# Starting the layer-0 own product one slab earlier, with the scale statistics, the own transposes and the clock-keeping matmuls redistributed over PSUM banks 6 and 7

A Trainium2 kernel in raw Bass, reviewed for correctness before it was run.

## The reference

~~~python
import numpy as np
import jax
import jax.numpy as jnp
def _softmax(x, axis=-1):
    return jax.nn.softmax(x, axis=axis)
def _gelu(x):
    return jax.nn.gelu(x, approximate=True)
def _silu(x):
    return jax.nn.silu(x)
def _sigmoid(x):
    return jax.nn.sigmoid(x)
def _layernorm(x, axis=-1, eps=1e-05):
    m = jnp.mean(x, axis=axis, keepdims=True)
    v = jnp.var(x, axis=axis, keepdims=True)
    return (x - m) / jnp.sqrt(v + eps)
def _scatter_add(tgt, idx, src, axis=0):
    return tgt.at[idx].add(src)
def _segment_sum(src, seg, n):
    return jax.ops.segment_sum(src, seg, n)
kernel_name = 'mk_gnn_resnorm_d2_gnn_r32_d7d7f8'
def setup_inputs(seed: int=0):
    np.random.seed(seed)
    _w = jnp.asarray
    def _rec_inputs():
        import jax
        import jax.numpy as jnp
        _gk = jax.random.key(seed)
        x = -0.0002117 + 1 * jax.random.normal(jax.random.fold_in(_gk, 1), (3125, 256), jnp.float32)
        src = jax.random.randint(jax.random.fold_in(_gk, 2), (50000,), 0, 3125, jnp.int32)
        dst = jax.random.randint(jax.random.fold_in(_gk, 3), (50000,), 0, 3125, jnp.int32)
        _o = jnp.argsort(dst, stable=True)
        src = src[_o]
        dst = dst[_o]
        return (x, src, dst)
    x, src, dst = _rec_inputs()
    def _L0_gnn_setup():
        import jax, jax.numpy as jnp
        import numpy as np
        N = 3125
        E = 100000
        IN_DIM = 256
        def _edge_vals(rows):
            deg = jnp.zeros((N,), dtype=jnp.float32).at[rows].add(1.0)
            deg = jnp.where(deg == 0, 1.0, deg)
            return 1.0 / deg[rows]
        def _layer(x, rows, cols, vals, W, b):
            neigh = jax.ops.segment_sum(vals[:, None] * x[cols], rows, num_segments=N)
            cat = jnp.concatenate([x, neigh], axis=1)
            return jax.nn.relu(cat @ W.T + b)
        key = jax.random.key(seed)
        k1, k2, k3, k4, k5 = jax.random.split(key, 5)
        features = jax.random.normal(k1, (N, IN_DIM), dtype=jnp.float32)
        rows = jax.random.randint(k2, (E,), 0, N, dtype=jnp.int64)
        cols = jax.random.randint(k3, (E,), 0, N, dtype=jnp.int64)
        s0 = 1.0 / np.sqrt(2 * IN_DIM)
        W0 = jax.random.normal(k4, (256, 2 * IN_DIM), dtype=jnp.float32) * s0
        b0 = jnp.zeros((256,), dtype=jnp.float32)
        s1 = 1.0 / np.sqrt(2 * 256)
        W1 = jax.random.normal(k5, (256, 2 * 256), dtype=jnp.float32) * s1
        b1 = jnp.zeros((256,), dtype=jnp.float32)
        return {'features': features, 'rows': rows, 'cols': cols, 'W0': W0, 'b0': b0, 'W1': W1, 'b1': b1}
    _L0_gnn_all = _L0_gnn_setup()
    _L0_gnn_in = {k: v for k, v in _L0_gnn_all.items() if k in ('W0', 'b0', 'W1', 'b1')}
    del _L0_gnn_all
    def _L1_gnn_setup():
        import jax, jax.numpy as jnp
        import numpy as np
        N = 3125
        E = 50000
        IN_FEATS = 256
        OUT_FEATS = 256
        MAXK = 32
        def _maxk(x, k):
            _, idx = jax.lax.top_k(x, k)
            rows = jnp.arange(x.shape[0])[:, None]
            mask = jnp.zeros_like(x).at[rows, idx].set(1.0)
            return x * mask
        key = jax.random.key(seed)
        k1, k2, k3, k4, k5 = jax.random.split(key, 5)
        feat = jax.random.normal(k1, (N, IN_FEATS), dtype=jnp.float32)
        W_self = jax.random.normal(k2, (IN_FEATS, OUT_FEATS), dtype=jnp.float32) * (1.0 / np.sqrt(IN_FEATS))
        W_neigh = jax.random.normal(k3, (IN_FEATS, OUT_FEATS), dtype=jnp.float32) * (1.0 / np.sqrt(IN_FEATS))
        src = jax.random.randint(k4, (E,), 0, N, dtype=jnp.int64)
        dst = jax.random.randint(k5, (E,), 0, N, dtype=jnp.int64)
        return {'feat': feat, 'W_self': W_self, 'W_neigh': W_neigh, 'src': src, 'dst': dst}
    _L1_gnn_all = _L1_gnn_setup()
    _L1_gnn_in = {k: v for k, v in _L1_gnn_all.items() if k in ('W_self', 'W_neigh')}
    del _L1_gnn_all
    return {'x': x, 'src': src, 'dst': dst, 'L0_gnn_W0': _L0_gnn_in['W0'], 'L0_gnn_b0': _L0_gnn_in['b0'], 'L0_gnn_W1': _L0_gnn_in['W1'], 'L0_gnn_b1': _L0_gnn_in['b1'], 'L1_gnn_W_self': _L1_gnn_in['W_self'], 'L1_gnn_W_neigh': _L1_gnn_in['W_neigh']}
def reference(x, src, dst, L0_gnn_W0, L0_gnn_b0, L0_gnn_W1, L0_gnn_b1, L1_gnn_W_self, L1_gnn_W_neigh):
    import jax
    import jax.numpy as jnp
    def _L0_gnn_ref(features, rows, cols, W0, b0, W1, b1):
        import jax, jax.numpy as jnp
        import numpy as np
        N = 3125
        E = 100000
        IN_DIM = 256
        def _edge_vals(rows):
            deg = jnp.zeros((N,), dtype=jnp.float32).at[rows].add(1.0)
            deg = jnp.where(deg == 0, 1.0, deg)
            return 1.0 / deg[rows]
        def _layer(x, rows, cols, vals, W, b):
            neigh = jax.ops.segment_sum(vals[:, None] * x[cols], rows, num_segments=N)
            cat = jnp.concatenate([x, neigh], axis=1)
            return jax.nn.relu(cat @ W.T + b)
        vals = _edge_vals(rows)
        x = _layer(features, rows, cols, vals, W0, b0)
        x = _layer(x, rows, cols, vals, W1, b1)
        return x
    def _L1_gnn_ref(feat, W_self, W_neigh, src, dst):
        import jax, jax.numpy as jnp
        import numpy as np
        N = 3125
        E = 50000
        IN_FEATS = 256
        OUT_FEATS = 256
        MAXK = 32
        def _maxk(x, k):
            _, idx = jax.lax.top_k(x, k)
            rows = jnp.arange(x.shape[0])[:, None]
            mask = jnp.zeros_like(x).at[rows, idx].set(1.0)
            return x * mask
        n = feat.shape[0]
        h_self = feat @ W_self
        h_neigh = feat @ W_neigh
        h_sparse = _maxk(h_neigh, MAXK)
        msg = h_sparse[src]
        summed = jax.ops.segment_sum(msg, dst, num_segments=n)
        deg = jax.ops.segment_sum(jnp.ones((src.shape[0],), dtype=feat.dtype), dst, num_segments=n)
        neigh = summed / jnp.maximum(deg, 1.0)[:, None]
        return h_self + neigh
    x = _layernorm(x + _L0_gnn_ref(x, src, dst, L0_gnn_W0, L0_gnn_b0, L0_gnn_W1, L0_gnn_b1), axis=-1)
    x = _layernorm(x + _L1_gnn_ref(x, L1_gnn_W_self, L1_gnn_W_neigh, src, dst), axis=-1)
    return x
_drawn_inputs = setup_inputs
def setup_inputs(seed=0):
    import zlib
    import numpy as np
    out = dict(_drawn_inputs(seed))
    spreads = {'L0_gnn_b0': (0.0, 0.1), 'L0_gnn_b1': (0.0, 0.1)}
    factors = {}
    for name, (base, spread) in spreads.items():
        noise = np.random.default_rng([zlib.crc32(name.encode()), seed]).standard_normal(out[name].shape)
        drawn = base * np.exp(spread * noise) if base else spread * noise
        out[name] = jnp.asarray(drawn.astype(out[name].dtype))
    for name, factor in factors.items():
        out[name] = (out[name] * factor).astype(out[name].dtype)
    return out
~~~

## The kernel before

This version passed the check below.

Parts that the change does not touch are left out, as marked.

~~~python
from contextlib import ExitStack
import concourse.bass as bass
from concourse import mybir
N, E, F = 3125, 50000, 256
P = 125
NT = N // P
CH = E // P
PARTS = ((0, 112), (112, P))
BOTH = 16 * len(PARTS)
SLAB = N + 3
G = 4
W = 25
WT = P // W
NW = N // W
QW = 5
QKEY = NT * QW
QN = N // QW
QJ = 2
QS = P
SETS = [(0, 7), (7, 13), (13, 19), (19, 25)]
FILLS = len(SETS)
EW = 5 * P
EWP = EW + 3
XC = [0, 7, 13, 19, 25]
PICKS = [(0, 125), (125, QN)]
TWOS = (8, 12, 16, 20)
OWN = {t: [] for t in range(4)}
for _t in range(4, NT):
    _n = sum(map(len, OWN.values()))
    OWN[_t] = [_n, _n + 1] if _t in TWOS else [_n]
PACK = 128
KEEP = {0: 4, 1: 2, 2: 2, 3: 2}
KEY = NT * W
B0W = 13
EQ, EG = 4, CH // 4
YS = 2.0 ** 10
NSC = 8
NST = 16
PC = P + 1
REG = NT * PC
HELD = 8
CR = 6
ZG = 5
MAXK = 32
TINY = 2.0 ** -16
EPS = 1e-5
NEG = -3.0e38
ROUND = 12582912.0
TG = [4, 8, 5, 8]
TG0 = [0, 4, 12, 17]
DG = [(0, 9), (9, 17), (17, 25)]
F32, F16, I32, U16 = mybir.dt.float32, mybir.dt.float16, mybir.dt.int32, mybir.dt.uint16
ALU = mybir.AluOpType
ACT = mybir.ActivationFunctionType
X = mybir.AxisListType.X
ds = bass.ds
def gnn(nc, x, src, dst, w0, b0, w1, b1, wself, wneigh, out):
    ctx = ExitStack()
    with ctx:
        sem_names = set()
        def sem(name):
            assert name not in sem_names
            sem_names.add(name)
            return ctx.enter_context(nc.semaphore(name))
# ... lines 65 to 81 left out
        ones16 = keep("ones16", [P, 1], F16)
        scales = keep("scales", [128, 2 * NSC], F32)
        unscale = keep("unscale", [128, 8], F32)
        rdeg = [keep(f"rdeg{l}", [P, NT], F32) for l in range(2)]
# ... lines 86 to 88 left out
        epsy = keep("epsy", [P, 1], F32)
        xs32 = xs[:, :, :].bitcast(F32)
        shared_at = keep.at
        bld = Arena(shared_at, nc.sbuf_usable_end)
# ... lines 93 to 106 left out
        xstage = bld("xstage", [P, F], F32)
        own = bld("own", [P, 2, 2 * F], F32)
        x_junk = own[:, :, :].bitcast(F16).rearrange("p a f -> p (a f)")
        slab = [bld(f"slab{i}", [P, SLAB], F16) for i in range(2)]
        slab3 = [t[:, 0:N].rearrange("p (b d) -> p b d", d=P) for t in slab]
# ... lines 112 to 117 left out
        w_parts = [held[3 + l]("w_parts%d" % l, [128, 2, 2, 2 * F], F16) for l in range(2)]
        onesf = held[5]("onesf", [1, 128], F32)
        identf = held[5]("identf", [128, 128], F32)
        bcol = held[5]("bcol", [128, 2], F32)
        stat = held[5]("stat", [128, NST], F32)
        stat_r = held[5]("stat_r", [NST, 2], F32)
        sv = held[5]("sv", [1, 2, NST], F32)
        sparse_sum = held[5]("sparse_sum", [1, 1], F32)
        bound = held[5]("bound", [1, NSC], F32)
        bound2 = held[5]("bound2", [1, NSC], F32)
        svi = held[5]("svi", [1, 8], I32)
        sbits = held[5]("sbits", [1, 8], I32)
# ... lines 130 to 200 left out
        c_dram = nc.dram_tensor("c_dram", (NT, P, N), F16).ap()
        wparts_dram = nc.dram_tensor("wparts_dram", (2, 128, 8 * F), F16).ap()
        own_dram = nc.dram_tensor("own_dram", (NT, P, F), F32).ap()
        own1_dram = nc.dram_tensor("own1_dram", (NT, P, F), F32).ap()
        z_dram = nc.dram_tensor("z_dram", (NT, P, F), F32).ap()
        x_t = x.rearrange("(t p) f -> t p f", p=P)
        out_t = out.rearrange("(t p) f -> t p f", p=P)
        pair = [ctx.enter_context(nc.psum_tensor(f"pair{i}", [128, 8, 128], F32)) for i in range(2)]
        both = [t[:, :, :].rearrange("p (b w) c -> p b (w c)", b=2) for t in pair]
        bank = [pair[i // 2][:, 4 * (i % 2):4 * (i % 2) + 4, :].rearrange("p w c -> p (w c)") for i in range(4)]
        bank += [ctx.enter_context(nc.psum_tensor(f"bank{i}", [128, 512], F32)) for i in range(4, 8)]
# ... lines 212 to 272 left out
        def _(sp):
            def load_edges(j, e, first, more):
                by_row = e.rearrange("(p c) -> p c", c=EQ * P)
                sp.dma_start(edges_i[:, j, 0:EQ * P], by_row).then_inc(first, 16)
                sp.dma_start(edges_i[0:EG - 1, j, EQ * P:EW], by_row[1:EG, 0:P]).then_inc(more, 16)
                sp.dma_start(edges_i[EG - 1:EG, j, EQ * P:EW], by_row[0:1, 0:P]).then_inc(more, 16)
# ... lines 279 to 294 left out
            def store_own(t):
                sp.wait_ge(own_copied, t + 2)
                sp.dma_start(own_dram[t], own[:, t % 2, 0:F]).then_inc(own_stored[t % 2], 16)
            for t in range(NT - 1):
                for o in OWN[t]:
# ... lines 300 to 388 left out
        def _(pool):
# ... lines 390 to 399 left out
            nc.gpsimd.memset(shift128[:, :], float(PACK)).then_inc(const_ready, 1)
            nc.gpsimd.memset(identf[:, :], 0.0).then_inc(pool_step, 1)
            nc.gpsimd.memset(ident16[:, :], 0.0).then_inc(pool_step, 1)
            pool.wait_ge(pool_step, 2)
            nc.gpsimd.memset(identx[:, :], 0.0).then_inc(pool_step, 1)
            pool.wait_ge(pool_step, 3)
            for m, n in ((identf, 128), (ident16, PC), (identx, P)):
                nc.gpsimd.affine_select(out=m[:, :], in_=m[:, :], compare_op=ALU.not_equal, fill=1.0, base=0,
                                        pattern=[[-1, n]], channel_multiplier=1).then_inc(const_ready, 1)
            nc.gpsimd.memset(stat[:, :], 0.0).then_inc(const_ready, 1)
            nc.gpsimd.iota(iota128[:, :], [[1, 128]], base=0, channel_multiplier=0,
                           allow_small_or_imprecise_dtypes=True).then_inc(const_ready, 1)
# ... lines 412 to 414 left out
            for i in range(2):
                nc.gpsimd.memset(slab[i][:, N:SLAB], 0.0).then_inc(const_ready, 1)
            nc.gpsimd.memset(onesf[:, :], 1.0).then_inc(const_ready, 1)
            nc.gpsimd.memset(onesq[:, :], 1.0).then_inc(const_ready, 1)
            nc.gpsimd.iota(iota16[:, :], [[1, KEY]], base=0, channel_multiplier=0,
# ... lines 420 to 430 left out
            for c in range(2):
                w_eye = ws_nat[:, c, c * 128:(c + 1) * 128]
                nc.gpsimd.tensor_tensor(w_eye, w_eye, identf[:, :], ALU.add).then_inc(eye_added, 1)
            steps = [3]
            def step(ins):
# ... lines 436 to 438 left out
            def split_a0(t):
                pool.wait_ge(own_copied, t + 2)
                a0 = own[:, t % 2, F:2 * F]
                nc.gpsimd.tensor_copy(xs[:, t, 0:F], a0).then_inc(a0_hi, 1)
# ... lines 443 to 477 left out
        NCONST = 23
        @block.vector
        def _(dve):
# ... lines 481 to 543 left out
            for l in range(2):
                for h in range(2):
                    at = 6 + 2 * l + h
                    v.tensor_reduce(stat[:, at:at + 1], w_nat[:, l, h, :], X, ALU.add, apply_absolute_value=True).then_inc(w_sums, 1)
            unpack(0)
            dve.wait_ge(const_ready, NCONST)
# ... lines 550 to 566 left out
            def general_table():
# ... lines 568 to 580 left out
                v.engine_nop().then_inc(edge_keys, 2)
                step(v.tensor_reduce(wlim[:, 1, :], hi_f[:, 1], X, ALU.max))
                step(v.tensor_reduce(wlim[:, 0, :], hi_f[:, 1], X, ALU.min))
                for j in range(2):
                    for g in range(EQ):
                        last = v.tensor_scalar(wdiag[:, j, g, :], identf[0:EG, 0:EG], wlim[:, j, g:g + 1], None, ALU.mult)
                last.then_inc(diag_ready, 1)
                dve.wait_ge(keys_t, 1)
# ... lines 589 to 597 left out
                step(v.tensor_tensor(cover4[:, :], cover2[:, :], inc_f[:, :], ALU.mult))
                step(v.tensor_reduce(lim[:, 0:1], cover3[:, :], X, ALU.max))
                step(v.tensor_reduce(lim[:, 1:2], cover4[:, :], X, ALU.max))
                step(v.tensor_scalar(lim[:, 2:3], lim[:, 0:1], -1.0, float(CH), ALU.mult, ALU.add))
                step(v.tensor_tensor(lim[:, 3:4], lim[:, 1:2], lim[:, 2:3], ALU.subtract))
                step(v.tensor_scalar(lim[:, 4:5], lim[:, 3:4], 1.0 / G, (G - 1.0) / G + 0.5 / G - 0.5, ALU.mult, ALU.add))
                step(v.tensor_scalar(lim[:, 5:6], lim[:, 4:5], ROUND, -ROUND, ALU.add, ALU.add))
                v.tensor_scalar(lim[:, 6:7], lim[:, 5:6], 1.0, None, ALU.max).then_inc(win_lims, 1)
                dve.wait_ge(rows_t, 1)
                step(v.memset(rows[:, :, :], 0.0))
# ... lines 608 to 610 left out
                step(v.tensor_tensor_scan(rows[:, 1, 1:NW + 1], rows[:, 3, 0:NW], rows[:, 2, 0:NW], 0.0, ALU.mult, ALU.add))
                v.tensor_copy(table[:, :, :], rows[:, 0:2, :]).then_inc(table_ready, 1)
            def largest_x(c):
                dve.wait_ge(x_loaded[c], BOTH)
                v.tensor_reduce(stat[0:P, c:c + 1], xs32[:, XC[c]:XC[c + 1], :].rearrange("p t f -> p (t f)"), X, ALU.max,
                                apply_absolute_value=True).then_inc(stat_ready, 1)
            def largest_w():
                dve.wait_ge(b_loaded, 16)
                v.tensor_reduce(stat[:, 14:16], bcol[:, :].rearrange("p (h o) -> p h o", o=1), X, ALU.max,
                                apply_absolute_value=True).then_inc(stat_ready, 1)
                dve.wait_ge(wn_loaded, 16)
                v.tensor_reduce(stat[:, 12:14], wn_nat[:, :, :], X, ALU.max, apply_absolute_value=True
                                ).then_inc(stat_ready, 1)
                dve.wait_ge(eye_added, 2)
                v.tensor_reduce(stat[:, 10:12], ws_nat[:, :, :], X, ALU.max, apply_absolute_value=True
                                ).then_inc(stat_ready, 1)
            def bound_rows():
                dve.wait_ge(stat_psum, 1)
                v.tensor_reduce(stat_r[:, 0:1], bank[6][0:NST, 0:128], X, ALU.max).then_inc(stat_red, 1)
                v.tensor_reduce(stat_r[:, 1:2], bank[6][0:NST, 0:128], X, ALU.add).then_inc(stat_red, 1)
            def bounds():
                count = [0]
                def step(ins):
                    count[0] += 1
                    ins.then_inc(bound_step, 1)
                    dve.wait_ge(bound_step, count[0])
                dve.wait_ge(stat_row, 1)
                step(v.tensor_copy(sv[:, :, :], bank[6][0:1, 0:2 * NST].rearrange("p (a b) -> p a b", a=2)))
                step(v.tensor_scalar(sv[:, 0, 0:3].bitcast(I32), sv[:, 0, 0:3].bitcast(I32), 0.5, float((127 << 22) + (16 << 23)),
                                     ALU.mult, ALU.add))
                step(v.tensor_tensor(bound[:, :], sv[:, 0, 0::2], sv[:, 0, 1::2], ALU.max))
                step(v.tensor_tensor(bound[:, 0:1], bound[:, 0:1], bound[:, 1:2], ALU.max))
                step(v.scalar_tensor_tensor(bound[:, 1:2], bound[:, 0:1], bound[:, 3:4], bound[:, 7:8], ALU.mult, ALU.add))
                step(v.tensor_tensor(bound[:, 7:8], bound[:, 1:2], bound[:, 4:5], ALU.mult))
                step(v.tensor_tensor(sparse_sum[:, :], sv[:, 1, 12:13], sv[:, 1, 13:14], ALU.add))
                step(v.tensor_scalar(bound[:, 2:3], sparse_sum[:, :], 1.01 * F ** 0.5, None, ALU.mult))
                step(v.tensor_scalar(bound[:, 5:6], bound[:, 5:6], 1.0, None, ALU.add))
                step(v.tensor_scalar(bound2[:, :], bound[:, :], 1e-13, None, ALU.max))
                step(v.tensor_scalar(svi[:, 0:NSC], bound2[:, :].bitcast(I32), 0x7F800000, None, ALU.bitwise_and))
                step(v.tensor_scalar(sbits[:, 0:NSC], svi[:, 0:NSC], -1.0, float(268 << 23), ALU.mult, ALU.add))
                step(v.tensor_copy(srow[:, 0:NSC], sbits[:, 0:NSC].bitcast(F32)))
                v.tensor_scalar(srow[:, NSC:2 * NSC], svi[:, 0:NSC].bitcast(F32), 2.0 ** -14, None, ALU.mult).then_inc(scale_row, 1)
            def scales_out():
                dve.wait_ge(scale_psum, 1)
                v.tensor_copy(scales[:, :], bank[6][:, 32:32 + 2 * NSC]).then_inc(scale_ready, 1)
                dve.wait_ge(scale_ready, 1)
                v.tensor_tensor(unscale[:, 0:2], scales[:, NSC:NSC + 2], scales[:, NSC + 3:NSC + 5], ALU.mult
                                ).then_inc(unscale_ready, 1)
                v.tensor_scalar(unscale[:, 2:4], scales[:, NSC + 5:NSC + 7], 1.0 / YS, None, ALU.mult
                                ).then_inc(unscale_ready, 1)
                dve.wait_ge(unscale_ready, 2)
                v.tensor_tensor(unscale[:, 4:6], unscale[:, 0:2], scales[:, 1:NSC:6], ALU.mult).then_inc(unscale_ready, 1)
                v.tensor_tensor(unscale[:, 6:7], unscale[:, 3:4], scales[:, 2:3], ALU.mult).then_inc(unscale_ready, 1)
            def w_low(i):
                dve.wait_ge(w_hi, i + 1)
                hi, lo, w, by = halves(i)
                v.scalar_tensor_tensor(lo, w, by, hi, ALU.mult, ALU.subtract).then_inc(w_split, 1)
            def tr_copy(t, g):
                dve.wait_ge(tr_done, 4 * t + g + 1)
                v.tensor_copy(ct[:, TG0[g]:TG0[g] + TG[g], t, :], tr16[1][0:P, 0:TG[g], 0:PC]).then_inc(tr_free[1], 1)
            def general_hots(w):
                first = dve.value_load(table[0:1, 0, ds(w, 1)], min_val=0, max_val=CH)
                g0 = dve.value_load(table[0:1, 1, ds(w, 1)], min_val=0, max_val=NW * CH)
                g1 = dve.value_load(table[0:1, 1, ds(w + 1, 1)], min_val=0, max_val=NW * CH)
                off = woff[:, ds(w, 1)]
                with dve.Fori(g0, g1) as j:
                    chunk = nc.s_assert_within((j - g0) * G + first, 0, CH,
                                               skip_runtime_bounds_check_because="groups cover whole chunks up to the padding")
                    for k in range(G):
# ... lines 680 to 739 left out
            with dve.If(total < E):
# ... lines 741 to 751 left out
                with dve.Fori(1, NT) as t:
                    for u in range(WT):
                        general_hots(t * WT + u)
                        if u == 1:
                            v.tensor_copy(xstage[:, :], xs32[:, ds(t - 1, 1), :].rearrange("p o f -> p (o f)")).then_inc(own_staged, 1)
                first_trees()
            def invert(T):
# ... lines 759 to 779 left out
            for T in range(NT):
# ... lines 781 to 783 left out
                v.scalar_tensor_tensor(part[T % 2][:, F:2 * F], t2[T % 2][:, :], 0.0, part[T % 2][:, 0:F],
                                       ALU.max, ALU.subtract).then_inc(lo_ready, 1)
                if T + 1 < NT:
                    invert(T + 1)
# ... lines 788 to 816 left out
            for T in range(NT):
# ... lines 818 to 827 left out
                dve.wait_ge(t2_ready, NT + T + 1)
                v.scalar_tensor_tensor(t[:, :], t[:, :], 0.0, x_in[b][:, :], ALU.max, ALU.add).then_inc(x_read, 1)
                if K >= 0:
                    largest(K, 1)
# ... lines 832 to 867 left out
        def _(act):
# ... lines 869 to 887 left out
            def weights_out(l, h):
                act.wait_ge(wt_psum, 2 * l + h + 1)
                b = bank[6 + h]
                a.activation(w_t[l][:, :, h * 128:(h + 1) * 128],
                             b[:, :].rearrange("p (c o) -> p c o", c=4), ACT.Copy).then_inc(wt_copied, 1)
            def slots_out(k):
                lo, hi = PICKS[k]
# ... lines 895 to 904 left out
            def square_x(c):
# ... lines 906 to 908 left out
                n = (XC[c + 1] - XC[c]) * F
                a.activation(x_junk[:, 0:n], xs32[:, XC[c]:XC[c + 1], :].rearrange("p t f -> p (t f)"), ACT.Square, scale=TINY,
                             accum_out=stat[0:P, c:c + 1]).then_inc(squared, 1)
            def quick_copy(t, f):
                act.wait_ge(win_done, FILLS * t + f + 1)
                if f == 0 and t > 1:
                    act.wait_ge(slab_stored[t % 2], BOTH * (t // 2))
                lo, hi = SETS[f]
# ... lines 917 to 949 left out
            def tr_copy(t, g):
                act.wait_ge(tr_done, 4 * t + g + 1)
                a.activation(ct[:, TG0[g]:TG0[g] + TG[g], ds(t, 1), :].rearrange("p b o s -> p (b o) s"),
                             tr16[g % 2][0:P, 0:TG[g], 0:PC], ACT.Copy).then_inc(tr_free[g % 2], 1)
            def own_t(t):
                act.wait_ge(own_tp, t + 1)
                a.activation(x_t32[:, :, :], xp, ACT.Copy).then_inc(own_tcopied, 1)
            def own_copy(t, par, m):
                act.wait_ge(own_done, t + 1)
                act.wait_ge(own_stored[par], 16 * m + 16)
                act.wait_ge(a0_split, t + 1)
                a.activation(own[:, par, :], bank[6][0:P, :], ACT.Copy, scale=scales[0:P, 1:2]).then_inc(own_copied, 1)
            def ready_for_own():
                act.wait_ge(unscale_ready, 4)
                act.sem_inc(own_copied, 1)
                for i in range(2):
                    act.sem_inc(own_stored[i], 16)
            def w_high(i):
                act.wait_ge(eye_added, 2)
                hi, _, w, by = halves(i)
                a.activation(hi, w, ACT.Copy, scale=by).then_inc(w_hi, 1)
            def quick_copies():
                quick_copy(0, FILLS - 1)
                square_x(2)
                for t in range(1, NT):
                    if t == HELD:
                        act.wait_ge(w_stored, 32)
                    own = OWN[t]
                    quick_copy(t, 0)
                    if t == 4:
                        ready_for_own()
                    tr_copy(t - 1, 0)
                    quick_copy(t, 1)
                    if own:
                        own_copy(own[0], own[0] % 2, own[0] // 2)
                    if own and own[0] + 1 < NT:
                        own_t(own[0] + 1)
                    if 3 < t < 6:
                        w_high(2 * t - 8)
                    quick_copy(t, 2)
                    tr_copy(t - 1, 2)
                    if 3 < t < 6:
                        w_high(2 * t - 7)
                    quick_copy(t, 3)
                    if t == 3:
                        own_t(0)
                    if len(own) > 1:
                        own_copy(own[1], own[1] % 2, own[1] // 2)
                        if own[1] + 1 < NT:
                            own_t(own[1] + 1)
                for g in (0, 2):
                    tr_copy(NT - 1, g)
            def copies():
                for u in range(WT):
                    win_copy(0, 0, u)
                ready_for_own()
                for i in range(4):
                    w_high(i)
                for m0, m1 in ((0, HELD // 2), (HELD // 2, NT // 2)):
                    if m0:
                        act.wait_ge(w_stored, 32)
                    with act.Fori(m0, m1) as m:
                        t = m * 2 + 1
                        for par, tt in ((1, t), (0, t + 1)):
                            for u in range(WT):
# ... lines 1015 to 1017 left out
                                if u == 1:
                                    own_t(tt - 1)
                                if u == 4:
                                    own_copy(tt - 1, 1 - par, m)
                for g in range(4):
                    tr_copy(NT - 1, g)
# ... lines 1024 to 1027 left out
            with act.If(total < E):
# ... lines 1029 to 1031 left out
                copies()
                own_t(NT - 1)
                own_copy(NT - 1, 0, NT // 2)
            def tr_out(i):
                act.wait_ge(tp_done, i + 1)
# ... lines 1037 to 1123 left out
            for T in range(NT):
                act.wait_ge(var3, T + 1)
                a.activation(sd[T % 2][:, 0:1], mv[T % 2][:, 1:2], ACT.Sqrt, bias=epsb[:, :]).then_inc(sd3, 1)
        @block.tensor
        def _(pe):
            mm = nc.tensor.matmul
            def keep_clock(b, n):
                for _i in range(n):
                    mm(b[:, :], warm[:, 0:128], warm[:, 128:640], start=True, stop=True, skip_group_check=True)
            pe.wait_ge(warm_ready, 1)
            keep_clock(bank[3], 14)
            for g in range(EQ):
                pe.wait_ge(before_ready, g + 1)
                for out, lo, hi in ((bank[0], 0, 4 * P), (bank[1], 4 * P, QN)):
                    last = mm(out[0:EG, 0:hi - lo], ones_h[:, :], before[:, g, lo:hi], start=g == 0, stop=g == EQ - 1,
                              skip_group_check=True)
                    if g == EQ - 1:
                        last.then_inc(firsts_b, 1)
            def weights_t(l, h):
                for c in range(4):
                    last = nc.tensor.transpose(bank[6 + h][:, c * 128:(c + 1) * 128],
                                               w_nat[:, l, h, c * 128:(c + 1) * 128], identf[:, :])
                last.then_inc(wt_psum, 1)
            keep_clock(bank[3], 8)
            pe.wait_ge(w_loaded, 32)
            pe.wait_ge(const_ready, 7)
# ... lines 1150 to 1152 left out
            pe.wait_ge(const_ready, 5)
            keep_clock(bank[3], 4)
            for k, (lo, hi) in enumerate(PICKS):
                for blk in range(2):
                    out = both[1][:, blk, 0:hi - lo] if k else bank[4][:, blk * hi:(blk + 1) * hi]
                    mm(out, ones_row[:, :], minus_row[:, lo:hi], start=True, stop=False, skip_group_check=True)
                    for g in range(EQ):
                        if k == 0 and blk == 0:
                            pe.wait_ge(pick_ready, g + 1)
                            pe.wait_ge(pieces_ready, 2)
                        at = (g + blk) * P
                        for n, m in enumerate((quint, piece[:, 0], piece[:, 1])):
                            last = mm(out, m[:, at:at + 128], pick[:, g, lo:hi],
                                      start=False, stop=g == EQ - 1 and n == 2, skip_group_check=True)
                        if k:
                            keep_clock(bank[7], 1)
                last.then_inc(picked, 1)
                if k == 0:
                    pe.wait_ge(wt_copied, 2)
            def fill(t, f):
                n = FILLS * t + f
# ... lines 1174 to 1182 left out
                for u in range(SETS[f][1] - SETS[f][0]):
                    last = mm(pair[f % 2][:, u, 0:QKEY], hots[f][:, u, 0, :], hots[f][:, u, 1, 1:QKEY + 1], start=True, stop=True,
                              skip_group_check=True)
                last.then_inc(win_done, 1)
            pe.wait_ge(wt_copied, 2)
            for f in range(FILLS):
                fill(0, f)
                if f < FILLS - 1:
                    keep_clock(bank[7], KEEP[0])
            for h in range(2):
                weights_t(1, h)
            pe.wait_ge(count_ready, 2)
            pe.wait_ge(const_ready, NCONST)
            for k in range(2):
                last = mm(bank[5][0:1, 0:1], hits[:, k:k + 1], onesq[:, 0:1], start=k == 0, stop=k == 1)
            last.then_inc(counted, 1)
            def general_table():
                pe.wait_ge(edge_keys, 2)
                for j, (m, b) in enumerate(((srcp, bank[0]), (key, bank[1]))):
                    for g in range(EQ):
                        last = nc.tensor.transpose(b[0:P, g * EG:(g + 1) * EG], m[:, g, :], identf[0:EG, 0:EG])
                last.then_inc(keys_t, 1)
                pe.wait_ge(diag_ready, 1)
                for j in range(2):
                    for g in range(EQ):
                        last = mm(bank[2 + j][0:P, g * EG:(g + 1) * EG], onesq[0:EG, :], wdiag[:, j, g, :],
                                  start=True, stop=True)
                last.then_inc(lims_b, 1)
                pe.wait_ge(win_lims, 1)
                mm(bank[4][0:1, 0:P], lim[:, 2:3], identf[0:P, 0:P], start=True, stop=True)
                mm(bank[4][0:1, 128:128 + P], lim[:, 6:7], identf[0:P, 0:P], start=True, stop=True).then_inc(rows_t, 1)
                pe.wait_ge(table_ready, 1)
            def bounds_t():
                pe.wait_ge(squared, 3)
                pe.wait_ge(stat_ready, 4)
                pe.wait_ge(w_sums, 4)
                pe.wait_ge(wt_copied, 4)
                nc.tensor.transpose(bank[6][0:NST, 0:128], stat[:, :], identf[:, :]).then_inc(stat_psum, 1)
            def bounds_row():
                pe.wait_ge(stat_red, 2)
                mm(bank[6][0:1, 0:NST], stat_r[:, 0:1], identf[0:NST, 0:NST], start=True, stop=True)
                mm(bank[6][0:1, NST:2 * NST], stat_r[:, 1:2], identf[0:NST, 0:NST], start=True, stop=True).then_inc(stat_row, 1)
            def scales_b():
                pe.wait_ge(scale_row, 1)
                mm(bank[6][:, 32:32 + 2 * NSC], onesf[:, :], srow[:, :], start=True, stop=True).then_inc(scale_psum, 1)
            pe.wait_ge(matched_ready, 1)
            pe.sem_inc(jobs_done, G)
            def job(q, k, start, stop):
                pe_kw = dict(start=start, stop=stop, skip_group_check=True)
                mm(bank[2 * q][0:P, 0:B0W * W], src_hot[k][:, 0:P], key_hot[k][:, 0:B0W * W], **pe_kw)
                mm(bank[2 * q + 1][0:P, 0:(NT - B0W) * W], src_hot[k][:, 0:P], key_hot[k][:, B0W * W:KEY], **pe_kw
                   ).then_inc(jobs_done, 1)
            def window(t, par, u):
                w = t * WT + u
                q = (par + u) % 2
                g0 = pe.value_load(table[0:1, 1, ds(w, 1)], min_val=0, max_val=NW * CH)
                g1 = pe.value_load(table[0:1, 1, ds(w + 1, 1)], min_val=0, max_val=NW * CH)
                pe.wait_ge(win_free, w + 1)
                for k in range(G):
                    pe.wait_ge(hot_ready, g0 * G + k + 1)
                    job(q, k, k == 0, False)
                with pe.If(g0 + 1 < g1):
                    with pe.Fori(g0 + 1, g1) as j:
                        for k in range(G):
                            pe.wait_ge(hot_ready, j * G + k + 1)
                            job(q, k, False, False)
            def transposes(t, par, g):
                pe.wait_ge(slab_ready, t + 1)
                pe.wait_ge(tr_free[g % 2], 2 * t + g // 2 + 1)
                for i in range(TG[g]):
                    last = nc.tensor.transpose(tr16[g % 2][:, i, 0:P],
                                               slab[par][:, (TG0[g] + i) * P:(TG0[g] + i) * P + 128], ident16[:, 0:P])
                last.then_inc(tr_done, 1)
            def in_parts(out, lhs, w, halves=(0, 1)):
                for h in halves:
                    for k, (pt, q) in enumerate(((0, 0), (0, 1), (1, 0))):
                        last = mm(out, lhs(2 * pt + h), w[:, h, q, :], start=h == 0 and k == 0, stop=h == 1 and k == 2,
                                  skip_group_check=True)
                return last
            def turn(out, parts, done):
                for c in range(4):
                    last = mm(out[:, c, :], parts[:, c * 128:(c + 1) * 128], ident16[:, 0:P], start=True, stop=True)
                last.then_inc(done, 1)
            def own_transposes(t, rows_):
                for h in range(2):
                    last = nc.tensor.transpose(xp[:, h, :], rows_[:, h * 128:(h + 1) * 128], identx[:, :])
                last.then_inc(own_tp, 1)
            def own_staged_transposes(t):
                pe.wait_ge(own_staged, t + 1)
                own_transposes(t, xstage)
            def own_product(t, h):
                if h == 0:
                    pe.wait_ge(own_tcopied, t + 1)
                    pe.wait_ge(own_copied, t + 1)
                    pe.wait_ge(wt_copied, 2)
                last = mm(bank[6][0:P, :].rearrange("p (a f) -> p a f", a=2), x_t32[:, h, :], w0_t[:, h::2, :], start=h == 0, stop=h == 1,
                          skip_group_check=True)
                if h == 1:
                    last.then_inc(own_done, 1)
            def windows():
                for u in range(WT):
                    window(0, 0, u)
                pe.wait_ge(tr_cleared, 4)
                with pe.Fori(0, NT // 2) as m:
                    t = m * 2 + 1
                    for par, tt in ((1, t), (0, t + 1)):
                        for u in range(WT):
                            window(tt, par, u)
                            if u < 4:
                                transposes(tt - 1, 1 - par, u)
                            if u == 1:
                                own_staged_transposes(tt - 1)
                            if u >= 3:
                                own_product(tt - 1, u - 3)
            def fills():
                pe.wait_ge(tr_cleared, 2)
                pe.wait_ge(wt_copied, 4)
                for t in range(1, NT):
                    par = (t - 1) % 2
                    own = OWN[t]
                    fill(t, 0)
                    if t == 2:
                        bounds_t()
                    if t in KEEP:
                        keep_clock(bank[7], KEEP[t])
                    if own:
                        own_product(own[0], 0)
                    transposes(t - 1, par, 0)
                    fill(t, 1)
                    if t == 3:
                        scales_b()
                    if t in KEEP:
                        keep_clock(bank[7], KEEP[t])
                    if own:
                        own_product(own[0], 1)
                    transposes(t - 1, par, 1)
                    if own and own[0] + 1 < NT:
                        own_transposes(own[0] + 1, xs32[:, own[0] + 1, :])
                    fill(t, 2)
                    if t == 2:
                        bounds_row()
                    if t in KEEP:
                        keep_clock(bank[7], KEEP[t])
                    transposes(t - 1, par, 2)
                    if len(own) > 1:
                        own_product(own[1], 0)
                    fill(t, 3)
                    if t in KEEP:
                        keep_clock(bank[7], KEEP[t])
                    if len(own) > 1:
                        own_product(own[1], 1)
                        if own[1] + 1 < NT:
                            own_transposes(own[1] + 1, xs32[:, own[1] + 1, :])
                    transposes(t - 1, par, 3)
                    if t == 3:
                        own_transposes(0, xs32[:, 0, :])
                for g in range(4):
                    transposes(NT - 1, 0, g)
            def block_of(T, t):
                return region[T][:, t * PC:t * PC + (128 if t < NT - 1 else P)]
            def aggregate(l, T, t0, t1):
                k = l * NT + T
                if t0 == 0 and k > 2:
                    pe.wait_ge(t2_ready, k - 2)
                for t in range(t0, t1):
                    lhs = block_of(T, t)
                    ins = mm(agg[k % 3][0:lhs.shape[1], :], lhs, parts[l][:, t, :], start=t == 0, stop=t == NT - 1,
                             skip_group_check=True)
                if t1 == NT:
                    ins.then_inc(agg_done, 1)
            def turn_h(T):
                pe.wait_ge(lo_ready, T + 1)
                if T > 1:
                    pe.wait_ge(tp_copied, T - 1)
# ... lines 1357 to 1370 left out
            def degrees(T):
                pe.wait_ge(deg_split, T + 1)
                if T:
                    pe.wait_ge(deg_ready, T)
                mm(bank[7][0:P, T:T + 1], deg16[T % 2][:, 0, 0:P], ones16[:, :], start=True, stop=False, skip_group_check=True)
                mm(bank[7][0:P, T:T + 1], deg16[T % 2][:, 1, 0:P], ones16[:, :], start=False, stop=True, skip_group_check=True
                   ).then_inc(deg_done, 1)
            def layer_start():
# ... lines 1379 to 1392 left out
            with pe.If(total < E):
# ... lines 1394 to 1399 left out
                transposes(NT - 1, 0, 0)
                own_transposes(NT - 1, xs32[:, NT - 1, :])
                transposes(NT - 1, 0, 1)
                transposes(NT - 1, 0, 2)
                transposes(NT - 1, 0, 3)
                own_product(NT - 1, 0)
                own_product(NT - 1, 1)
                layer_start()
            degrees(0)
# ... lines 1409 to 1478 left out
_INS = ["x", "src", "dst", "L0_gnn_W0", "L0_gnn_b0", "L0_gnn_W1", "L0_gnn_b1", "L1_gnn_W_self", "L1_gnn_W_neigh"]
def kernel(**inputs):
# ... lines 1481 to 1486 left out
    for name in _INS:
        a = _np.ascontiguousarray(inputs[name])
        arrays[f"in_{name}_dram"] = a
        args.append(nc.dram_tensor(f"in_{name}_dram", a.shape, _mybir.dt.from_np(a.dtype), kind="ExternalInput").ap())
    out = nc.dram_tensor("out_dram", (N, F), _mybir.dt.float32, kind="ExternalOutput").ap()
# ... lines 1492 to 1495 left out
~~~

## The change

The own-row product of layer 0 now starts at slab 3 instead of slab 4, so only three slabs (8, 13, 18) have to carry two products. The first product runs before the scales are known, because the scale is applied only when ACT evacuates it in `own_copy`. To free bank 6 for that product, the statistics transpose, their row and the broadcast scales move to columns 256 to 431 of bank 7, beside the transposed x. The clock-keeping matmuls move to bank 6 and stop after slab 2.

~~~diff
--- before.py
+++ after.py
@@ -22,15 +22,15 @@
 EW = 5 * P
 EWP = EW + 3
 XC = [0, 7, 13, 19, 25]
 PICKS = [(0, 125), (125, QN)]
-TWOS = (8, 12, 16, 20)
-OWN = {t: [] for t in range(4)}
-for _t in range(4, NT):
+TWOS = (8, 13, 18)
+OWN = {t: [] for t in range(3)}
+for _t in range(3, NT):
     _n = sum(map(len, OWN.values()))
     OWN[_t] = [_n, _n + 1] if _t in TWOS else [_n]
 PACK = 128
-KEEP = {0: 4, 1: 2, 2: 2, 3: 2}
+KEEP = {0: 4, 1: 2, 2: 2}
 KEY = NT * W
 B0W = 13
 EQ, EG = 4, CH // 4
 YS = 2.0 ** 10
@@ -625,18 +625,18 @@
                 v.tensor_reduce(stat[:, 10:12], ws_nat[:, :, :], X, ALU.max, apply_absolute_value=True
                                 ).then_inc(stat_ready, 1)
             def bound_rows():
                 dve.wait_ge(stat_psum, 1)
-                v.tensor_reduce(stat_r[:, 0:1], bank[6][0:NST, 0:128], X, ALU.max).then_inc(stat_red, 1)
-                v.tensor_reduce(stat_r[:, 1:2], bank[6][0:NST, 0:128], X, ALU.add).then_inc(stat_red, 1)
+                v.tensor_reduce(stat_r[:, 0:1], bank[7][0:NST, 256:384], X, ALU.max).then_inc(stat_red, 1)
+                v.tensor_reduce(stat_r[:, 1:2], bank[7][0:NST, 256:384], X, ALU.add).then_inc(stat_red, 1)
             def bounds():
                 count = [0]
                 def step(ins):
                     count[0] += 1
                     ins.then_inc(bound_step, 1)
                     dve.wait_ge(bound_step, count[0])
                 dve.wait_ge(stat_row, 1)
-                step(v.tensor_copy(sv[:, :, :], bank[6][0:1, 0:2 * NST].rearrange("p (a b) -> p a b", a=2)))
+                step(v.tensor_copy(sv[:, :, :], bank[7][0:1, 384:384 + 2 * NST].rearrange("p (a b) -> p a b", a=2)))
                 step(v.tensor_scalar(sv[:, 0, 0:3].bitcast(I32), sv[:, 0, 0:3].bitcast(I32), 0.5, float((127 << 22) + (16 << 23)),
                                      ALU.mult, ALU.add))
                 step(v.tensor_tensor(bound[:, :], sv[:, 0, 0::2], sv[:, 0, 1::2], ALU.max))
                 step(v.tensor_tensor(bound[:, 0:1], bound[:, 0:1], bound[:, 1:2], ALU.max))
@@ -651,9 +651,9 @@
                 step(v.tensor_copy(srow[:, 0:NSC], sbits[:, 0:NSC].bitcast(F32)))
                 v.tensor_scalar(srow[:, NSC:2 * NSC], svi[:, 0:NSC].bitcast(F32), 2.0 ** -14, None, ALU.mult).then_inc(scale_row, 1)
             def scales_out():
                 dve.wait_ge(scale_psum, 1)
-                v.tensor_copy(scales[:, :], bank[6][:, 32:32 + 2 * NSC]).then_inc(scale_ready, 1)
+                v.tensor_copy(scales[:, :], bank[7][:, 416:416 + 2 * NSC]).then_inc(scale_ready, 1)
                 dve.wait_ge(scale_ready, 1)
                 v.tensor_tensor(unscale[:, 0:2], scales[:, NSC:NSC + 2], scales[:, NSC + 3:NSC + 5], ALU.mult
                                 ).then_inc(unscale_ready, 1)
                 v.tensor_scalar(unscale[:, 2:4], scales[:, NSC + 5:NSC + 7], 1.0 / YS, None, ALU.mult
@@ -975,13 +975,11 @@
                     if t == HELD:
                         act.wait_ge(w_stored, 32)
                     own = OWN[t]
                     quick_copy(t, 0)
-                    if t == 4:
-                        ready_for_own()
                     tr_copy(t - 1, 0)
                     quick_copy(t, 1)
-                    if own:
+                    if own and t > 3:
                         own_copy(own[0], own[0] % 2, own[0] // 2)
                     if own and own[0] + 1 < NT:
                         own_t(own[0] + 1)
                     if 3 < t < 6:
@@ -989,11 +987,14 @@
                     quick_copy(t, 2)
                     tr_copy(t - 1, 2)
                     if 3 < t < 6:
                         w_high(2 * t - 7)
+                    if t == 2:
+                        own_t(0)
                     quick_copy(t, 3)
                     if t == 3:
-                        own_t(0)
+                        ready_for_own()
+                        own_copy(0, 0, 0)
                     if len(own) > 1:
                         own_copy(own[1], own[1] % 2, own[1] // 2)
                         if own[1] + 1 < NT:
                             own_t(own[1] + 1)
@@ -1216,16 +1217,16 @@
                 pe.wait_ge(squared, 3)
                 pe.wait_ge(stat_ready, 4)
                 pe.wait_ge(w_sums, 4)
                 pe.wait_ge(wt_copied, 4)
-                nc.tensor.transpose(bank[6][0:NST, 0:128], stat[:, :], identf[:, :]).then_inc(stat_psum, 1)
+                nc.tensor.transpose(bank[7][0:NST, 256:384], stat[:, :], identf[:, :]).then_inc(stat_psum, 1)
             def bounds_row():
                 pe.wait_ge(stat_red, 2)
-                mm(bank[6][0:1, 0:NST], stat_r[:, 0:1], identf[0:NST, 0:NST], start=True, stop=True)
-                mm(bank[6][0:1, NST:2 * NST], stat_r[:, 1:2], identf[0:NST, 0:NST], start=True, stop=True).then_inc(stat_row, 1)
+                mm(bank[7][0:1, 384:384 + NST], stat_r[:, 0:1], identf[0:NST, 0:NST], start=True, stop=True)
+                mm(bank[7][0:1, 384 + NST:384 + 2 * NST], stat_r[:, 1:2], identf[0:NST, 0:NST], start=True, stop=True).then_inc(stat_row, 1)
             def scales_b():
                 pe.wait_ge(scale_row, 1)
-                mm(bank[6][:, 32:32 + 2 * NSC], onesf[:, :], srow[:, :], start=True, stop=True).then_inc(scale_psum, 1)
+                mm(bank[7][:, 416:416 + 2 * NSC], onesf[:, :], srow[:, :], start=True, stop=True).then_inc(scale_psum, 1)
             pe.wait_ge(matched_ready, 1)
             pe.sem_inc(jobs_done, G)
             def job(q, k, start, stop):
                 pe_kw = dict(start=start, stop=stop, skip_group_check=True)
@@ -1269,13 +1270,14 @@
                 last.then_inc(own_tp, 1)
             def own_staged_transposes(t):
                 pe.wait_ge(own_staged, t + 1)
                 own_transposes(t, xstage)
-            def own_product(t, h):
+            def own_product(t, h, first=False):
                 if h == 0:
                     pe.wait_ge(own_tcopied, t + 1)
-                    pe.wait_ge(own_copied, t + 1)
-                    pe.wait_ge(wt_copied, 2)
+                    if not first:
+                        pe.wait_ge(own_copied, t + 1)
+                    pe.wait_ge(wt_copied, 4)
                 last = mm(bank[6][0:P, :].rearrange("p (a f) -> p a f", a=2), x_t32[:, h, :], w0_t[:, h::2, :], start=h == 0, stop=h == 1,
                           skip_group_check=True)
                 if h == 1:
                     last.then_inc(own_done, 1)
@@ -1303,40 +1305,39 @@
                     fill(t, 0)
                     if t == 2:
                         bounds_t()
                     if t in KEEP:
-                        keep_clock(bank[7], KEEP[t])
+                        keep_clock(bank[6], KEEP[t])
                     if own:
-                        own_product(own[0], 0)
+                        own_product(own[0], 0, own[0] == 0)
                     transposes(t - 1, par, 0)
                     fill(t, 1)
                     if t == 3:
                         scales_b()
                     if t in KEEP:
-                        keep_clock(bank[7], KEEP[t])
+                        keep_clock(bank[6], KEEP[t])
                     if own:
                         own_product(own[0], 1)
                     transposes(t - 1, par, 1)
                     if own and own[0] + 1 < NT:
                         own_transposes(own[0] + 1, xs32[:, own[0] + 1, :])
                     fill(t, 2)
                     if t == 2:
+                        own_transposes(0, xs32[:, 0, :])
                         bounds_row()
                     if t in KEEP:
-                        keep_clock(bank[7], KEEP[t])
+                        keep_clock(bank[6], KEEP[t])
                     transposes(t - 1, par, 2)
                     if len(own) > 1:
                         own_product(own[1], 0)
                     fill(t, 3)
                     if t in KEEP:
-                        keep_clock(bank[7], KEEP[t])
+                        keep_clock(bank[6], KEEP[t])
                     if len(own) > 1:
                         own_product(own[1], 1)
                         if own[1] + 1 < NT:
                             own_transposes(own[1] + 1, xs32[:, own[1] + 1, :])
                     transposes(t - 1, par, 3)
-                    if t == 3:
-                        own_transposes(0, xs32[:, 0, :])
                 for g in range(4):
                     transposes(NT - 1, 0, g)
             def block_of(T, t):
                 return region[T][:, t * PC:t * PC + (128 if t < NT - 1 else P)]
~~~

## The check

The check is the build for the chip, then a run in the instruction-level simulator with its race detector on. The run must end, and the outputs must be finite and agree with the reference within bounds. The ways it can end:

A. it passes
B. a data race: two accesses to the same memory (SBUF, PSUM or DRAM) that nothing orders, a PSUM bank conflict among them
C. a semaphore race: a wait that different increments can meet, or an increment or clear that is not ordered with a wait and can change what the wait sees
D. deadlock or hang: instructions wait on each other for ever, whether the build finds the cycle, the simulator stops, or the run times out
E. NaN or inf turns up in an output or on the way
F. wrong values: finite, but they differ from the reference by more than the check allows
G. a read of memory that was never written or still holds another tile's data, or an access out of bounds
H. the build refuses the kernel: no space, an operand or instruction that the hardware rules do not allow, or a check of the builder such as low-precision accumulation
I. the chip stops the program with an error

## The review, before the run

**Schedule counts.** `OWN` now runs over t = 3..24, which is 22 slots plus 3 doubles, so 25 products. The sequence is 3:[0], 7:[4], 8:[5,6], 13:[11,12], 18:[17,18], 24:[24]. Every tile appears once and tile 24 stays at t = 24. Safe.

**`own_copied`.** `ready_for_own` adds 1 and `own_copy(0)` adds 1, both at the end of ACT's t = 3. `own_product(1, 0)` on PE at t = 4 waits for 2. The `first` call skips the wait for 1, and ACT has no earlier read of a product to protect. `own_stored[0] >= 16` is met by the `sem_inc`. Safe.

**Deadlock.** Of the own-product semaphores, PE at t = 3 needs only `own_tcopied >= 1`. That comes from `own_t(0)` in ACT's t = 2, after `tr_copy(1, 2)`, and PE's t = 2 supplies what both need. `ready_for_own` waits for `unscale_ready >= 4`, which needs `scales_b` after fill(3,1). PE reaches that without any `own_copied` wait. SP's `store_own(0)` moves to iteration 3, and its wait for 2 is met at the end of ACT's t = 3. No cycle is visible. Pool's hidden schedule is a small risk.

**Bank 6.** `fills` begins with `wt_copied >= 4`, so `weights_out` has finished before `keep_clock(bank[6], ...)`. `KEEP` has no entry for 3, so no clock matmul falls between `own_product(0, 0)` and `own_product(0, 1)`. PE is the only user of the bank until `own_copy(0)`, which waits for `own_done`. Safe.

**SBUF.** `bounds_t` waits for `squared` 3 and `stat_ready` 4, so x is loaded before the earlier `own_transposes(0)`. `x_t32` is rewritten by `own_t(1)` only after `own_tp` 2, which follows `own_product(0, 1)`. The split of tile 0 over `xs` follows `own_copied` 2. Safe as far as shown.

**Bank 7.** `xp` is not shown, but 2×125 fp32 columns and the choice of column 256 place it at the front of bank 7. PE then writes `xp` and the statistics there, ACT reads `xp`, and DVE reads the statistics. The columns are disjoint, but the Trainium skill's PSUM page says engines collide per bank and 32-partition quadrant, whatever the address. The existing `degrees` code keeps to this: `if T: pe.wait_ge(deg_ready, T)` guards separate columns of one bank.

- `bounds_row` writes against ACT's `own_t(0)` read: ordered. ACT first passes `tr_copy(1, 2)`, whose `tr_done` PE raises after `bounds_row`.
- `scales_b` against `own_t(0)`: ordered by `own_tcopied >= 1`.
- `own_transposes(0)` against `bound_rows`: PE writes bank 7 before the `stat_red >= 2` wait inside `bounds_row`. Only a hots wait in fill(2,1) or fill(2,2) could order it, or the `tr_free[1]` wait in transposes(1,1,1), and that holds only if DVE runs `bound_rows` before producing those hots or before that `tr_copy`.
- The `sv` copy on DVE and `own_t(0)` on ACT both read bank 7 after `bounds_row` with nothing between them.
- `own_transposes(1)` against `scales_out`: at t = 3 PE runs `scales_b`, `own_product(0, 1)`, `transposes(2, 0, 1)`, `own_transposes(1)`. The waits after `scales_b` are `slab_ready >= 3` (ACT) and `tr_free[1] >= 2*2+0+1 = 5`. With one initial count, the fifth is DVE's `tr_copy(1, 3)`. That copy depends on PE's t = 2, so it very likely sits before `scales_out` in DVE's order. PE can therefore write `xp` while DVE reads `bank[7][:, 416:416 + 2 * NSC]` on all partitions. No wait on `scale_ready` or `unscale_ready` stands on PE before it.

Previously bank 6 held the statistics, and `own_product(0)` waited for `own_copied >= 1`, hence for `unscale_ready`. Bank 7 received no `xp` until after `scales_b`, and the two sets never shared a bank. The move dropped that protection.

**Numerics.** The product is unscaled in PSUM either way, and `scale=scales[0:P, 1:2]` still applies on evacuation. Every matmul that writes `xp`, the statistics, their row or the scales in bank 7 is a single start/stop write, so the cleared written-bits harm nothing there. Values should be right if timing permits.

**Least trusted:** `own_transposes(1)` on bank 7 after `scales_b`, then `own_transposes(0)` ahead of the `stat_red` wait.

A 0.31, B 0.54, C 0.02, D 0.06, E 0.01, F 0.02, G 0.02, H 0.01, I 0.01

Forecast: B.

## The result

The version failed with a data race.

~~~text
PsumBankConflict: PSUM bank conflict (core 0): PE WRITE(bank7) and the earlier DVE READ(bank7) both use PSUM bank 7, partitions 0-31, and nothing orders them: the earlier instruction is DVE instruction #61 and engine PE is only synchronized with DVE instructions through #58. Two engines may not access one 2048-byte PSUM bank within the same 32-partition quadrant at the same time, reads included and whether or not their bytes overlap (here partitions 0-15 on DVE and 0-127 on PE): the bank is one single-ported RAM per partition and the hardware does not arbitrate. On trn2 the NEFF runs to completion and NRT reports TRAINIUM_NC_ERROR_TYPE_PSUM_COLLISION (NRT_EXEC_COMPLETED_WITH_ERR, code 1004), a colliding read can return corrupted data and a colliding Activation or DVE write is mostly dropped; measured for every pairing of a PE write, an Activation read or write and a DVE read or write in one block, clean across quadrants and across banks. Order the two with a semaphore wait, or put them on different banks. (neuron-cc's scheduler fences such pairs, in a pass concourse does not run; Tile serializes the accesses to each PSUM bank.)
Prior Instruction I-1264 : DVE TensorReduce out=[dt.float32@stat_r_97_set+1:[[2, 16], [1, 1]]] in=[dt.float32@bank7_set+256:[[512, 16], [1, 128]]] op=AluOpType.add axis=AxisListType.X  update:S[stat_red]++1
Current Instruction I-7356 :  PE Matmult out=[dt.float32@bank7_set:[[512, 128], [1, 125]]] in=[dt.float32@identx_81_set:[[125, 125], [1, 125]], dt.float32@xs_50_set:[[6400, 125], [1, 128]]] start_tensor_calc=True stop_tensor_calc=True is_transpose=True tile_size=(128, 128) tile_position=(0, 0) 
  F
~~~

## The repair

A later version passed the same check. Against the failing version:

~~~diff
--- before.py
+++ after.py
@@ -974,32 +974,33 @@
                 for t in range(1, NT):
                     if t == HELD:
                         act.wait_ge(w_stored, 32)
                     own = OWN[t]
                     quick_copy(t, 0)
                     tr_copy(t - 1, 0)
                     quick_copy(t, 1)
                     if own and t > 3:
                         own_copy(own[0], own[0] % 2, own[0] // 2)
-                    if own and own[0] + 1 < NT:
+                    if t > 3 and own[0] + 1 < NT:
                         own_t(own[0] + 1)
                     if 3 < t < 6:
                         w_high(2 * t - 8)
                     quick_copy(t, 2)
                     tr_copy(t - 1, 2)
                     if 3 < t < 6:
                         w_high(2 * t - 7)
-                    if t == 2:
+                    if t == 1:
                         own_t(0)
                     quick_copy(t, 3)
                     if t == 3:
                         ready_for_own()
                         own_copy(0, 0, 0)
+                        own_t(1)
                     if len(own) > 1:
                         own_copy(own[1], own[1] % 2, own[1] // 2)
                         if own[1] + 1 < NT:
                             own_t(own[1] + 1)
                 for g in (0, 2):
                     tr_copy(NT - 1, g)
             def copies():
                 for u in range(WT):
                     win_copy(0, 0, u)
@@ -1298,51 +1299,56 @@
                                 own_product(tt - 1, u - 3)
             def fills():
                 pe.wait_ge(tr_cleared, 2)
                 pe.wait_ge(wt_copied, 4)
                 for t in range(1, NT):
                     par = (t - 1) % 2
                     own = OWN[t]
                     fill(t, 0)
                     if t == 2:
+                        pe.wait_ge(own_tcopied, 1)
                         bounds_t()
                     if t in KEEP:
                         keep_clock(bank[6], KEEP[t])
                     if own:
                         own_product(own[0], 0, own[0] == 0)
                     transposes(t - 1, par, 0)
                     fill(t, 1)
                     if t == 3:
                         scales_b()
                     if t in KEEP:
                         keep_clock(bank[6], KEEP[t])
                     if own:
                         own_product(own[0], 1)
                     transposes(t - 1, par, 1)
-                    if own and own[0] + 1 < NT:
+                    if t == 1:
+                        own_transposes(0, xs32[:, 0, :])
+                    if t > 3 and own[0] + 1 < NT:
                         own_transposes(own[0] + 1, xs32[:, own[0] + 1, :])
                     fill(t, 2)
                     if t == 2:
-                        own_transposes(0, xs32[:, 0, :])
                         bounds_row()
                     if t in KEEP:
                         keep_clock(bank[6], KEEP[t])
                     transposes(t - 1, par, 2)
                     if len(own) > 1:
                         own_product(own[1], 0)
                     fill(t, 3)
                     if t in KEEP:
                         keep_clock(bank[6], KEEP[t])
                     if len(own) > 1:
                         own_product(own[1], 1)
                         if own[1] + 1 < NT:
                             own_transposes(own[1] + 1, xs32[:, own[1] + 1, :])
                     transposes(t - 1, par, 3)
+                    if t == 3:
+                        pe.wait_ge(scale_ready, 1)
+                        own_transposes(1, xs32[:, 1, :])
                 for g in range(4):
                     transposes(NT - 1, 0, g)
             def block_of(T, t):
                 return region[T][:, t * PC:t * PC + (128 if t < NT - 1 else P)]
             def aggregate(l, T, t0, t1):
                 k = l * NT + T
                 if t0 == 0 and k > 2:
                     pe.wait_ge(t2_ready, k - 2)
                 for t in range(t0, t1):
~~~

## Which parts matter

Each of these was run through the same check:

- only the part of the repair at lines 991 to 991 (from `if t == 2:`) of the failing version: deadlocked ("DeadlockException: Deadlock detected! / simulate(): machine quiescent with 31 timeline(s) still parked — deadlock: /   core 0 I-1266: parked on SemWait { wait: SyncWait { sync_type: semaphore, id: 161, ant_name: Some("tr_done"), wait_mode: sem_ge_imm, wait_value: Some(6), wait_reg: None }, receive_overhead_ns: 7 }")
- only the part of the repair at lines 1307 to 1307 (from `bounds_t()`) of the failing version: deadlocked ("DeadlockException: Deadlock detected! / simulate(): machine quiescent with 35 timeline(s) still parked — deadlock: /   core 0 I-1263: parked on SemWait { wait: SyncWait { sync_type: semaphore, id: 125, ant_name: Some("stat_psum"), wait_mode: sem_ge_imm, wait_value: Some(1), wait_reg: None }, receive_overhead_ns: 7 }")
- only the part of the repair at lines 1325 to 1340 (from `own_transposes(0, xs32[:, 0, :])`) of the failing version: deadlocked ("DeadlockException: Deadlock detected! / simulate(): machine quiescent with 31 timeline(s) still parked — deadlock: /   core 0 I-1306: parked on SemWait { wait: SyncWait { sync_type: semaphore, id: 161, ant_name: Some("tr_done"), wait_mode: sem_ge_imm, wait_value: Some(10), wait_reg: None }, receive_overhead_ns: 7 }")
- the repair without its part at lines 983 to 983 (from `if own and own[0] + 1 < NT:`) of the failing version: failed with a data race ("RaceCondition: Single-core race (core 0) / WRITE(x_t32_80) without proper synchronization with prior op WRITE(x_t32_80) which is Activation instruction #40, but this WRITE is only synchronized with Activation instructions through #39. / Prior Instruction I-4947 : ACT Activation wait:S[own_tp]>=2 out=[dt.float32@x_t32_80_set:[[250, 128], [1, 250]]] in=[dt.float32@bank7_set:[[512, 128], [1, 250]], 0, 1, 0] func=ActivationFunctionType.Copy  update:S[own_tcopied]++1")
- the repair without its part at lines 991 to 991 (from `if t == 2:`) of the failing version: deadlocked ("DeadlockException: Deadlock detected! / simulate(): machine quiescent with 35 timeline(s) still parked — deadlock: /   core 0 I-1263: parked on SemWait { wait: SyncWait { sync_type: semaphore, id: 125, ant_name: Some("stat_psum"), wait_mode: sem_ge_imm, wait_value: Some(1), wait_reg: None }, receive_overhead_ns: 7 }")
- the repair without its part at lines 997 to 997 (from `if len(own) > 1:`) of the failing version: deadlocked ("DeadlockException: Deadlock detected! / simulate(): machine quiescent with 31 timeline(s) still parked — deadlock: /   core 0 I-1326: parked on SemWait { wait: SyncWait { sync_type: semaphore, id: 161, ant_name: Some("tr_done"), wait_mode: sem_ge_imm, wait_value: Some(14), wait_reg: None }, receive_overhead_ns: 7 }")

## Why

**The fault.** Two lines meet at t = 2 in `fills`:

- `nc.tensor.transpose(bank[7][0:NST, 256:384], ...)` in `bounds_t`, which moved the statistics into bank 7;
- `own_transposes(0, xs32[:, 0, :])`, moved to just before `bounds_row()`. It writes `xp`, and the tool shows its output at the start of `bank7_set`.

PE's order at t = 2 is fill(2,0), `bounds_t` (raises `stat_psum`), transposes(1,1,0), fill(2,1), transposes(1,1,1), fill(2,2), `own_transposes(0)`, `bounds_row`. After `stat_psum`, DVE runs the two reductions of `bound_rows`, which read bank 7, partitions 0-15. The first wait shown that tells PE they are finished is `pe.wait_ge(stat_red, 2)`, and it stands inside `bounds_row`, one line after the transpose.

The message matches. The current instruction reads `xs` with no offset, so it is tile 0. The prior one writes `stat_r_97_set+1` with `add`, so it is the second reduction. That is DVE #61, and PE is ordered only through #58. The columns are disjoint, but the check goes by bank and quadrant.

**The repair.** It reorders the users of bank 7 and joins them with semaphores, so it cures the fault.

- `own_transposes(0)` goes to t = 1, before `bounds_t` on PE. DVE's reductions wait for the later `stat_psum`, so the printed pair is ordered.
- `pe.wait_ge(own_tcopied, 1)` before `bounds_t` makes ACT's read of `xp` in `own_t(0)` finish before the statistics are written, and so before DVE reads them.
- `own_t(0)` moves to ACT's t = 1 to match.
- `own_transposes(1)` goes to the end of t = 3 behind `pe.wait_ge(scale_ready, 1)`, which the bank 7 read in `scales_out` raises. `own_t(1)` and the two `t > 3` guards follow. This concerns a second pair, not the printed one.

**The part runs.** Of these parts, the three run alone all deadlock.

- 991 alone: ACT waits in `own_t(0)` at t = 1 for `own_tp` 1, before `quick_copy(1, 3)`. PE raises it only after fill(2,2), behind transposes of slab 1, which wait for `slab_ready` 2. The increment of `slab_ready` is left out, so that link is inferred. The parked wait, `tr_done` 6, is `tr_copy(1, 1)`.
- 1307 alone: PE waits for `own_tcopied` 1 before `bounds_t`. ACT's `own_t(0)` needs `own_transposes(0)`, later in the same PE trip. `stat_psum` is never raised.
- 1325 to 1340 alone: `own_transposes(0)` is gone. ACT waits at t = 2 for `own_tp` 1, and PE's next own transpose stands behind `own_product(0, 0)`, which waits for `own_tcopied` 1. The printed wait, `tr_done` 10, is `tr_copy(2, 1)`.

Leaving out single parts:

- Without 991: PE waits for `own_tcopied` 1 before `bounds_t` at t = 2. ACT's `own_t(0)` at t = 2 comes after `tr_copy(1, 0)`, which needs `tr_done` 5 from PE's later transposes.
- Without 997: nothing calls `own_t(1)`, so `own_product(1, 0)` at t = 4 waits for `own_tcopied` 2. ACT cannot reach `own_t(2)`, because `tr_copy(3, 0)` needs transposes that PE issues after that product.
- Without 983: `own_t(1)` is issued twice in t = 3, both on `own_tp` 2, and the writes of `x_t32` race.

**Not settled.** No run is the repair without its `own_tcopied` wait or without its `scale_ready` wait, so the need for either rests on reading. Whether the original place of `own_transposes(1)` would also be flagged is not run. Merely exchanging `own_transposes(0)` and `bounds_row()` looks too little, since DVE's `sv` copy still reads bank 7 afterwards; not run.

## On a chip

Yes, if the two accesses overlap in time: the Trainium skill's PSUM page measured a TensorE write against a VectorE read in one bank and quadrant as a `PSUM_COLLISION` (status 1004), disjoint columns included, with the colliding reader mostly getting wrong data. Here that reader fills `stat_r`, from which the scales are computed. Whether the timing overlaps in this kernel on a chip is not shown.

## The review in hindsight

The forecast was right. The deciding step was the bullet "PE writes bank 7 before the `stat_red >= 2` wait inside `bounds_row`", joined to the rule that bank and quadrant count, not columns. The tool printed exactly that pair, and its output address confirms that `xp` is at the front of bank 7.

The weak point is the ranking. "Least trusted: `own_transposes(1)` on bank 7 after `scales_b`, then `own_transposes(0)`" puts first a hazard of t = 3, while the one that failed stands at t = 2. Both hazards would end in B, so the forecast did not depend on this, but PE's trip order puts `own_transposes(0)` ahead. The case against `own_transposes(1)` agrees with the repair's `scale_ready` wait, but no run tests it.

The bullet also left its own escape open: "Only a hots wait in fill(2,1) or fill(2,2) could order it". The DVE order that would close it is in left-out lines, so the doubt was fair. The tool's "through #58" against #61 settles it.

## What to carry to other kernels

When a result moves to another PSUM bank, list every PE write and every ACT or DVE read or write of the new bank in each engine's order, and find the semaphore between each pair on different engines. Disjoint columns do not help, because the conflict is per bank and 32-partition quadrant. A wait protects only what comes after it, so an instruction placed one line before the wait is not covered by it. When a producer moves to another trip, move its consumer and every wait between them together: here each of the three parts run alone deadlocked.
